# A change to a kernel

A Trainium2 kernel in raw Bass. Each change is traced through the code before it is run; then its result is given, and at the end why.

## The inputs

From the reference program:

~~~python
kernel_name = 'mk_lm_tower_d4_tok_ids512_r4_36b264'
~~~

The reference program's inputs, by name, type and shape:

~~~text
x: int32 [32, 128]
L0_tok_w: float32 [50257, 128]
L0_attn_ln1_w: float32 [4, 128]
L0_attn_ln1_b: float32 [4, 128]
L0_attn_ln2_w: float32 [4, 128]
L0_attn_ln2_b: float32 [4, 128]
L0_attn_s4_log_A_real: float32 [4, 2, 128, 32]
L0_attn_s4_A_imag: float32 [4, 2, 128, 32]
L0_attn_s4_C_re: float32 [4, 2, 128, 32]
L0_attn_s4_C_im: float32 [4, 2, 128, 32]
L0_attn_s4_log_dt: float32 [4, 2, 128]
L0_attn_s4_D: float32 [4, 2, 128]
L0_attn_s4_out_w: float32 [4, 2, 256, 128]
L0_attn_s4_out_b: float32 [4, 2, 256]
L0_attn_ff_w1: float32 [4, 1024, 128]
L0_attn_ff_b1: float32 [4, 1024]
L0_attn_ff_w2: float32 [4, 128, 512]
L0_attn_ff_b2: float32 [4, 128]
L0_ffn_ln1_g: float32 [128]
L0_ffn_ln1_b: float32 [128]
L0_ffn_wq: float32 [128, 128]
L0_ffn_wk: float32 [128, 128]
L0_ffn_wv: float32 [128, 128]
L0_ffn_wo: float32 [128, 128]
L0_ffn_ln2_g: float32 [128]
L0_ffn_ln2_b: float32 [128]
L0_ffn_wr: float32 [128, 64]
L0_ffn_w1: float32 [64, 128, 512]
L0_ffn_b1: float32 [64, 512]
L0_ffn_w2: float32 [64, 512, 128]
L0_ffn_b2: float32 [64, 128]
L1_attn_Wqkv: float32 [384, 128]
L1_attn_gamma: float32 [384]
L1_attn_beta: float32 [384]
L1_attn_Wproj: float32 [128, 128]
L1_attn_bproj: float32 [128]
L1_ffn_ln1_g: float32 [128]
L1_ffn_ln1_b: float32 [128]
L1_ffn_Wq: float32 [128, 128]
L1_ffn_bq: float32 [128]
L1_ffn_Wk: float32 [128, 128]
L1_ffn_bk: float32 [128]
L1_ffn_Wv: float32 [128, 128]
L1_ffn_bv: float32 [128]
L1_ffn_Wo: float32 [128, 128]
L1_ffn_bo: float32 [128]
L1_ffn_gate_W: float32 [128, 8]
L1_ffn_gate_b: float32 [8]
L1_ffn_W1: float32 [8, 128, 512]
L1_ffn_b1: float32 [8, 512]
L1_ffn_W2: float32 [8, 512, 128]
L1_ffn_b2: float32 [8, 128]
L2_attn_w_qkv: float32 [128, 384]
L2_attn_b_qkv: float32 [384]
L2_attn_w_out: float32 [128, 128]
L2_attn_b_out: float32 [128]
L2_ffn_Wg: float32 [128, 8]
L2_ffn_W1: float32 [8, 128, 128]
L2_ffn_b1: float32 [8, 128]
L2_ffn_W2: float32 [8, 128, 128]
L2_ffn_b2: float32 [8, 128]
L2_ffn_gamma: float32 [8, 128]
L2_ffn_beta: float32 [8, 128]
L3_attn_wq: float32 [128, 128]
L3_attn_bq: float32 [128]
L3_attn_wk: float32 [128, 128]
L3_attn_bk: float32 [128]
L3_attn_wv: float32 [128, 128]
L3_attn_bv: float32 [128]
L3_attn_wg: float32 [128, 128]
L3_attn_bg: float32 [128]
L3_ffn_gate_w: float32 [16, 128]
L3_ffn_re_w1: float32 [16, 128, 512]
L3_ffn_re_b1: float32 [16, 512]
L3_ffn_re_w2: float32 [16, 512, 128]
L3_ffn_re_b2: float32 [16, 128]
L3_ffn_se_w1: float32 [2, 128, 512]
L3_ffn_se_b1: float32 [2, 512]
L3_ffn_se_w2: float32 [2, 512, 128]
L3_ffn_se_b2: float32 [2, 128]
~~~

## The kernel

This version passes the check below. Parts that the changes do not touch are left out, as marked.

~~~python
from contextlib import ExitStack
import numpy as np
import concourse.bass as bass
from concourse import mybir
F32 = mybir.dt.float32
BF16 = mybir.dt.bfloat16
I32 = mybir.dt.int32
U32 = mybir.dt.uint32
ALU = mybir.AluOpType
ACT = mybir.ActivationFunctionType
AX_X = mybir.AxisListType.X
P = 128
B = 32
G = 4
NCH = B // G
W = G * P
# ... lines 17 to 41 left out
        sb = lambda name, shape, dt=F32: ctx.enter_context(nc.sbuf_tensor(name, shape, dt))
        self.h = sb("h", [P, B, P])
        self.x = sb("x", [P, B, P])
        self.ident = sb("ident", [P, P])
# ... lines 46 to 51 left out
    for rows, width in ((core.slots_in, P + 1), (core.returned, P)):
# ... lines 53 to 55 left out
class Stage:
# ... lines 57 to 66 left out
    def sb(self, name, shape, dt=F32):
        return self.ctx.enter_context(self.nc.sbuf_tensor(f"{self.name}_{name}", shape, dt))
    def ps(self, name, shape, dt=F32):
        return self.ctx.enter_context(self.nc.psum_tensor(f"{self.name}_{name}", shape, dt))
    def sem(self, name):
        self.sems.append(self.nc.alloc_semaphore(f"{self.name}_{name}"))
        return self.sems[-1]
def chunk(t, c):
    return t[:, bass.ds(c * G, G), :]
def flat(ap):
    return ap.rearrange("p a b -> p (a b)")
# ... lines 78 to 83 left out
            def _(sp):
                with nc.allow_non_contiguous_dma("token ids, one column per sequence"):
                    sp.dma_start(ids[:, :], ins["x"].rearrange("b s -> s b")).then_inc(ids_in, 16)
                sp.dma_start(core.ident[:, :], ins["ident"]).then_inc(const_in, 16)
                sp.wait_ge(const_in, 16)
                sp.wait_ge(ids_in, 16)
            @block.gpsimd
            def _(pool):
                nc.gpsimd.memset(core.zero[:, :], 0.0)
                nc.gpsimd.memset(core.neg_half[:, :], -0.5).then_inc(const_set, 1)
                pool.wait_ge(const_set, 1)
def stage_norm(core, name, src=None, dst=None, rows=None):
    src, dst = src or core.h, dst or core.x
# ... lines 97 to 106 left out
                def _(sp):
                    for k, row in enumerate(rows):
                        sp.dma_start(gain_bias[:, k, :], core.ins[row].partition_broadcast(P)).then_inc(rows_in, 16)
# ... lines 110 to 139 left out
            def _(pool):
                pool.wait_ge(var_done, 1)
                nc.gpsimd.tensor_tensor(rs[:, :], ve[:, :], core.neg_half[:, :], ALU.pow).then_inc(rstd_done, 1)
def s4_kernels(core, kf, ids, free):
    nc, ins = core.nc, core.ins
    N = NL * NS
    with Stage(core, "s4k") as st:
# ... lines 147 to 186 left out
        with nc.Block() as block:
            @block.gpsimd
            def _(pool):
                for b in range(B):
                    nc.gpsimd.indirect_dma_start(core.h[:, b, :], None, ins["L0_tok_w"],
                                                 bass.IndirectOffsetOnAxis(ids[:, b:b + 1], 0)).then_inc(rows_in, 16)
                pool.wait_ge(rows_in, 16 * B)
                pool.wait_ge(coef_done, 1)
                for n, layer in enumerate(range(NL - POOL_LAYERS, NL)):
                    if n:
                        pool.wait_ge(reduced, n)
                    multiply(nc.gpsimd, pool_rows, layer).then_inc(pool_mul, 1)
            @block.sync
            def _(sp):
                for k, name in enumerate(("s4_log_A_real", "s4_A_imag", "s4_C_re", "s4_C_im")):
                    sp.dma_start((raw[:, k - 1, :] if k else logs[:, 0:N]).rearrange("p (l n) -> p l n", n=NS),
                                 ins["L0_attn_" + name].rearrange("i j h n -> h (i j) n")).then_inc(raw_in, 16)
                sp.dma_start(dft[:, :, :], ins["dft"]).then_inc(raw_in, 16)
                with nc.allow_non_contiguous_dma("one value per channel and layer"):
                    sp.dma_start(logs[:, N:N + NL], ins["L0_attn_s4_log_dt"].rearrange("i j h -> h (i j)")).then_inc(raw_in, 16)
                    sp.dma_start(skip[:, :], ins["L0_attn_s4_D"].rearrange("i j h -> h (i j)")).then_inc(raw_in, 16)
                sp.wait_ge(raw_in, 16 * 7)
                start_zeroing(core, sp)
            @block.scalar
            def _(act):
                act.wait_ge(arg_done, 1)
                nc.scalar.activation(flat(trig[:, :, :]), flat(red[:, :, :]), ACT.Sin).then_inc(trig_done, 1)
                for g in range(NL // G):
                    act.wait_ge(tr_done, G * (g + 1))
                    nc.scalar.copy(chunk(ker_t, g), chunk(ps_t, g)).then_inc(trc_done, 1)
                    act.wait_ge(dft_done, g + 1)
                    for m in range(3):
                        nc.scalar.copy(chunk(kf[:, m], g), ps_f[:, g, m, :].rearrange("p (l n) -> p l n", n=P)).then_inc(kf_done, 1)
                act.wait_ge(kf_done, 3 * NL // G)
            @block.vector
            def _(dve):
                steps = [0]
                def then(*made):
                    made[-1].then_inc(chain, 1)
                    steps[0] += 1
                    dve.wait_ge(chain, steps[0])
# ... lines 228 to 298 left out
                src = ang[:, :, :]
                for c in (c1, c2, c3):
                    then(nc.vector.scalar_tensor_tensor(out=red[:, :, :], in0=turns[:, :, :], scalar=-c, in1=src,
                                                        op0=ALU.mult, op1=ALU.add))
                    src = red[:, :, :]
# ... lines 304 to 368 left out
            def _(pe):
                pe.wait_ge(raw_in, 16 * 7)
                for g in range(NL // G):
                    for layer in range(G * g, G * g + G):
                        pe.wait_ge(ker_done, layer + 1)
                        nc.tensor.transpose(ps_t[:, layer, :], ker[:, layer, :], core.ident[:, :]).then_inc(tr_done, 1)
# ... lines 375 to 380 left out
    def __init__(self, core, st, name=""):
        self.nc, self.core = core.nc, core
# ... lines 383 to 385 left out
        self.turn = st.sb(name + "turn", [P, 1])
# ... lines 387 to 463 left out
            def _(dve):
                dve.wait_ge(weights_in, 16 * (8 + DEPTH))
                nc.vector.tensor_scalar(out_w[:, :, 0:P], out_w[:, :, 0:P], 0.5, None, ALU.mult).then_inc(halved, 1)
                nc.vector.tensor_scalar(out_b[:, :, 0:P], out_b[:, :, 0:P], 0.5, None, ALU.mult).then_inc(halved, 1)
                dve.wait_ge(halved, 2)
# ... lines 469 to 474 left out
            def _(sp):
                for d in range(DEPTH):
                    ff.load(sp, d)
            @block.tensor
            def _(pe):
                for d in range(DEPTH):
                    s4.tensor(pe, d)
                    ff.tensor(pe, d)
            @block.scalar
            def _(act):
                for d in range(DEPTH):
                    s4.scalar(act, d)
                    ff.scalar(act, d)
            @block.gpsimd
            def _(pool):
                for d in range(DEPTH):
                    s4.gpsimd(pool, d)
                    ff.gpsimd(pool, d)
            @block.vector
            def _(dve):
                for d in range(DEPTH):
                    s4.vector(dve, d)
                    ff.vector(dve, d)
                dve.wait_ge(ff.res_done, NCH * DEPTH)
S4_STEPS = 2 * NCH
def late(i, n, before=0):
# ... lines 501 to 503 left out
        self.nc, self.core, self.u, self.dft, self.kf = core.nc, core, u, dft, kf
# ... lines 505 to 517 left out
        nc, base = self.nc, S4_STEPS * d
# ... lines 519 to 531 left out
        nc, base = self.nc, S4_STEPS * d
# ... lines 533 to 543 left out
        nc, base = self.nc, S4_STEPS * d
# ... lines 545 to 582 left out
        base = S4_STEPS * d
# ... lines 584 to 593 left out
        base = S4_STEPS * d
# ... lines 595 to 641 left out
        nc, base, norm = self.nc, S4_STEPS * d, self.norm
# ... lines 643 to 661 left out
        nc, base = self.nc, S4_STEPS * d
# ... lines 663 to 683 left out
class FeedForward:
    def __init__(self, core, st, u, norm_cols, b1, b2, ps_u, ps_t, ps_o):
        self.nc, self.core, self.u, self.norm_cols, self.b1, self.b2 = core.nc, core, u, norm_cols, b1, b2
# ... lines 687 to 692 left out
        self.xn = st.sb("xn", [P, 2, G, P])
        self.xt = st.sb("xt", [P, 2, W])
# ... lines 695 to 710 left out
        nc, core, base = self.nc, self.core, NCH * d
# ... lines 712 to 735 left out
    def scale(self, dve, d, i):
        base = NCH * d
        if base + i >= 2:
            dve.wait_ge(self.tr_done, base + i - 1)
        self.norm.scale(dve, self.xn[:, i % 2, :, :], chunk(self.core.x, i), base + i, i % 2).then_inc(self.normed, 1)
    def vector(self, dve, d):
        nc, core, base = self.nc, self.core, NCH * d
# ... lines 743 to 795 left out
        base = NCH * d
# ... lines 797 to 803 left out
        nc, base = self.nc, NCH * d
# ... lines 805 to 818 left out
    def transpose(self, pe, d, i):
        base = NCH * d
        pe.wait_ge(self.normed, base + i + 1)
        if base + i >= 2:
            pe.wait_ge(self.xt_done, base + i - 1)
        if i < 2:
            pe.wait_ge(self.s4.gelu_done, S4_STEPS * (d + 1) - 1 + i)
        for g in range(G):
            last = self.nc.tensor.transpose(self.ps_t[:, i % 2, P * g:P * g + P], self.xn[:, i % 2, g, :],
                                            self.core.ident[:, :])
        last.then_inc(self.tr_done, 1)
    def tensor(self, pe, d):
        nc, base = self.nc, NCH * d
# ... lines 832 to 873 left out
class Attention:
    def __init__(self, core, name, src, wq, wk, wv, softmax, scale, wo=None, bq=None, bk=None, bv=None, bo=None,
                 affine=None, wg=None, bg=None, dst=None, sums=None, norm=None):
        self.norm_to, self.norm_rows = norm or (None, ())
        self.dst, self.sums = dst, sums
        self.core, self.name, self.src = core, name, src
# ... lines 880 to 883 left out
    def run(self):
        core, nc, ins = self.core, self.core.nc, self.core.ins
        softmax, src = self.softmax, self.src
        NU = 2 * B
        with Stage(core, self.name) as st:
# ... lines 889 to 896 left out
            xt, qt, kt = (st.sb(n, [P, 2, W]) for n in ("xt", "qt", "kt"))
# ... lines 898 to 911 left out
            ps_p = st.ps("ps_p", [P, 2, 512])
# ... lines 913 to 924 left out
            with nc.Block() as block:
                @block.sync
                def _(sp):
# ... lines 928 to 932 left out
                    with nc.allow_non_contiguous_dma("one value per feature"):
                        for n in col_names:
                            sp.dma_start(col[n], ins[n].unsqueeze(1)).then_inc(sem["w_in"], 16)
                    for n in row_names:
                        sp.dma_start(row[n], ins[n].unsqueeze(0).partition_broadcast(P)).then_inc(sem["w_in"], 16)
# ... lines 938 to 941 left out
                def _(pe):
# ... lines 943 to 951 left out
                    def project_q(c):
                        pe.wait_ge(sem["xt"], c + 1)
# ... lines 954 to 959 left out
                        mm(ps_m[:, 1, :], w[self.wq][:, :], xt[:, c % 2, :], start=True, stop=True).then_inc(sem["q_mm"], 1)
                    def project_k(c):
                        mm(ps_m[:, 0, :], w[self.wk][:, :], xt[:, c % 2, :], start=True, stop=True).then_inc(sem["k_mm"], 1)
# ... lines 963 to 1052 left out
                def _(act):
                    act.wait_ge(sem["w_in"], 16 * loads)
                    def copy_xt(c):
# ... lines 1056 to 1060 left out
                        if self.affine:
                            nc.scalar.activation(xt[:, c % 2, :], ps_m[:, 0, :], ACT.Identity, bias=col[self.affine[1]],
                                                 scale=col[self.affine[0]]).then_inc(sem["xt"], 1)
                        else:
                            nc.scalar.copy(xt[:, c % 2, :], ps_m[:, 0, :]).then_inc(sem["xt"], 1)
                    def copy_q(c, what, bank, bias, to, is_stationary):
# ... lines 1067 to 1075 left out
                        else:
                            nc.scalar.copy(to[:, c % 2, :], ps_m[:, bank, :]).then_inc(sem[what], 1)
# ... lines 1078 to 1085 left out
                    def copy_pt(n):
# ... lines 1087 to 1089 left out
                        nc.scalar.copy(flat(pt[:, n % 2, :, :]), ps_p[:, n % 2, :]).then_inc(sem["pt"], 1)
                    def copy_ot(c):
# ... lines 1092 to 1094 left out
                        nc.scalar.copy(ot[:, c % 2, :], ps_m[:, 0, :]).then_inc(sem["ot"], 1)
# ... lines 1096 to 1123 left out
                def _(pool):
# ... lines 1125 to 1131 left out
                    for b in range(B):
                        c = b // G
                        if b % G == 0:
                            pool.wait_ge(sem["k" if softmax else "q"], c + 1)
                            if self.bo:
                                pool.wait_ge(sem["x_tr"], c + 1)
                                nc.gpsimd.tensor_tensor(chunk(core.x, c), chunk(core.x, c),
                                                        row[self.bo].broadcast_to((P, G, P)), ALU.add).then_inc(sem["bo"], 1)
# ... lines 1140 to 1157 left out
                def _(dve):
# ... lines 1159 to 1184 left out
                    def shift(n):
# ... lines 1186 to 1190 left out
                        tt(shifted[:, n % 2, :, :], bank4(ps_s[:, n % 2, :]),
                           mx[:, n % 2, :].unsqueeze(2).broadcast_to((P, UNIT, P)),
                           ALU.subtract).then_inc(sem["score_read"], 1)
# ... lines 1194 to 1240 left out
                    for n in range(NU + lag):
# ... lines 1242 to 1259 left out
                        if self.norm_to is not None and n < NU and c >= 2:
# ... lines 1261 to 1264 left out
                    if self.norm_to is not None:
# ... lines 1266 to 1268 left out
                    if self.norm_to is not None:
# ... lines 1270 to 1281 left out
BS = 256
BT = BS // P
C_L0 = 2 * (B * P * 2 // 64)
assert C_L0 == BS
def blocks_of(experts, k):
    return (B * P * k + experts * (BS - 1)) // BS
# ... lines 1288 to 1313 stand in the diff
        self.gates = st.sb("gates", [P, B, k])
        self.to = st.sb("to", [P, B, k], I32)
        self.tags = st.sb("tags", [P, B, k])
        self.blocks = blocks_of(experts, k)
        self.block_expert = st.sb("block_expert", [P, self.blocks], I32)
def stage_route(core, name, r, xt, x_rows, gate_w, gate_b=None, over="probs", gate="share", capacity=None,
                scatter=True):
    nc, ins, E, K = core.nc, core.ins, r.experts, r.k
    cols = B * E
    nbank = -(-cols // 512)
    width = min(cols, 512)
    with Stage(core, name) as st:
        w = st.sb("w", [P, E])
# ... lines 1327 to 1333 stand in the diff
        top, idx = st.sb("top", [P, B, 8]), st.sb("idx", [P, B, 8], U32)
# ... lines 1335 to 1349 stand in the diff
            @block.sync
            def _(sp):
                sp.dma_start(w[:, :], gate_w).then_inc(sem["in"], 16)
                sp.dma_start(iota[:, :, :], ins["iota_row"].unsqueeze(1)).then_inc(sem["in"], 16)
                sp.dma_start(tri[:, :], ins["tri"]).then_inc(sem["in"], 16)
                sp.dma_start(token[:, :], ins["token"]).then_inc(sem["in"], 16)
                if gate_b is not None:
                    sp.dma_start(bias[:, :, :], gate_b.unsqueeze(0).partition_broadcast(P)).then_inc(sem["in"], 16)
# ... lines 1358 to 1378 stand in the diff
                if gate == "softmax":
                    act.wait_ge(sem["keyed"], 1)
                    nc.scalar.activation(flat(topk[:, :, :]), flat(topm[:, :, :]), ACT.Exp).then_inc(sem["keyed_exp"], 1)
                if sc:
                    for b in range(B):
                        sc.scalar(act, b)
            @block.vector
            def _(dve):
                made = [0]
                def then(*i):
                    i[-1].then_inc(sem["chain"], 1)
                    made[0] += 1
                    dve.wait_ge(sem["chain"], made[0])
# ... lines 1392 to 1398 stand in the diff
                dve.wait_ge(sem["mm"], 1)
                got = ps_l[:, :, 0:width].rearrange("p n (b e) -> p (n b) e", e=E)
                if gate_b is not None:
                    then(tt(lg[:, :, :], got, bias[:, :, :].broadcast_to((P, B, E)), ALU.add))
                else:
                    then(nc.vector.tensor_copy(lg[:, :, :], got))
                if over == "probs":
                    then(nc.vector.tensor_reduce(mx[:, :], lg[:, :, :], AX_X, ALU.max))
                    tt(lg[:, :, :], lg[:, :, :], per_tile(mx), ALU.subtract).then_inc(sem["sub"], 1)
# ... lines 1408 to 1413 left out
                    values = lg
                for b in range(B):
                    i = nc.vector.max(top[:, b, :], values[:, b, :])
                then(i)
                for b in range(B):
# ... lines 1419 to 1424 stand in the diff
                    if gate == "softmax":
                        tt(topm[:, :, :], top[:, :, 0:K], top[:, :, 0:1].broadcast_to((P, B, K)),
                           ALU.subtract).then_inc(sem["keyed"], 1)
                        dve.wait_ge(sem["keyed_exp"], 1)
                    else:
                        then(nc.vector.tensor_copy(topk[:, :, :], top[:, :, 0:K]))
# ... lines 1431 to 1454 stand in the diff
                    then(ts(nb[:, :], nb[:, :], magic, None, ALU.add))
                    then(ts(nb[:, :], nb[:, :], magic, None, ALU.subtract))
                    then(nc.vector.tensor_tensor_scan(end[:, :], nb[:, :], nb[:, :], 0.0, ALU.add, ALU.bypass))
                    then(tt(start[:, 0, :], end[:, :], nb[:, :], ALU.subtract))
                    then(ts(start[:, 0, :], start[:, 0, :], float(BS), None, ALU.mult))
                    nblk = r.blocks
                    then(tt(past[:, :, :], end[:, :].unsqueeze(1).broadcast_to((P, nblk, E)),
                            iota[:, 0, 0:nblk].unsqueeze(2).broadcast_to((P, nblk, E)), ALU.is_le))
                    then(nc.vector.tensor_reduce(which[:, :], past[:, :, :], AX_X, ALU.add))
                    then(ts(which[:, :], which[:, :], float(E - 1), None, ALU.min))
                    then(nc.vector.tensor_copy(r.block_expert[:, :], which[:, :]))
                    then(tt(pos[:, :, :], before, start[:, :, :].broadcast_to((P, B, E)), ALU.add))
                else:
                    then(nc.vector.tensor_copy(pos[:, :, :], before))
                for k in range(K):
                    then(tt(picked[:, :, :], pos[:, :, :], oh[:, k, :, :], ALU.mult))
                    then(nc.vector.tensor_reduce(posk[:, :, k], picked[:, :, :], AX_X, ALU.add))
                if capacity is None:
                    then(nc.vector.tensor_copy(r.to[:, :, :], posk[:, :, :]))
                else:
                    then(ts(drop[:, :, :], posk[:, :, :], float(capacity), None, ALU.is_ge))
                    then(ts(posk[:, :, :], posk[:, :, :], float(capacity - 1), None, ALU.min))
                    then(nc.vector.scalar_tensor_tensor(out=slot[:, :, :], in0=idxf[:, :, :], scalar=float(capacity),
                                                        in1=posk[:, :, :], op0=ALU.mult, op1=ALU.add))
                    then(ts(spare[:, :, :], slot[:, :, :], float(SLOTS), None, ALU.subtract))
                    then(tt(spare[:, :, :], spare[:, :, :], drop[:, :, :], ALU.mult))
                    then(tt(slot[:, :, :], slot[:, :, :], spare[:, :, :], ALU.subtract))
# ... lines 1482 to 1489 left out
            def _(pool):
                pool.wait_ge(sem["placed"], 1)
                if sc:
                    sc.gpsimd(pool)
class Scatter:
    STAGED = 4
    def __init__(self, core, st, r, x_rows):
        self.core, self.nc, self.r, self.x_rows = core, core.nc, r, x_rows
        self.staged = st.sb("staged", [P, self.STAGED, r.k, P + 1])
        self.copied, self.tagged = st.sem("copied"), st.sem("tagged")
# ... lines 1500 to 1503 left out
    def scalar(self, act, b):
        K = self.r.k
        self.free(act, b)
        self.nc.scalar.copy(self.staged[:, b % self.STAGED, :, 0:P],
                            self.x_rows[:, b:b + 1, :].broadcast_to((P, K, P))).then_inc(self.copied, 1)
# ... lines 1509 to 1511 left out
    def gpsimd(self, pool):
        K = self.r.k
        pool.wait_ge(self.core.zeroed, 32)
        for b in range(B):
            pool.wait_ge(self.copied, b + 1)
# ... lines 1517 to 1521 left out
        for wrote in self.wrote:
            pool.wait_ge(wrote, 16 * K * B // self.STAGED)
# ... lines 1524 to 1533 left out
def stage_experts(core, name, r, blocks, packed, rows_in, func, grouped, norm=False):
    nc, ins = core.nc, core.ins
    F = 2 * P + 1
    M = packed.shape[2] // F
    with Stage(core, name) as st:
# ... lines 1539 to 1546 left out
        xt, mid = st.sb("xt", [P, 2, BS]), st.sb("mid", [P, 2, M, BS])
# ... lines 1548 to 1562 left out
        per = 3
# ... lines 1564 to 1567 left out
        with nc.Block() as block:
# ... lines 1569 to 1586 left out
            def _(pe):
                def turn(g, k):
                    pe.wait_ge(loaded[k], 16 * per * (g // RING + 1))
                    if late(g, 2):
                        pe.wait_ge(x_t, g - 1)
                    for t in range(BT):
                        last = nc.tensor.transpose(ps_t[:, k % 2, P * t:P * t + P], xin[:, k, t, 0:P], core.ident[:, :])
                    last.then_inc(x_tr, 1)
# ... lines 1595 to 1626 left out
            def _(act):
                def copy_x(g, k):
# ... lines 1629 to 1631 left out
                    nc.scalar.copy(xt[:, k % 2, :], ps_t[:, k % 2, 0:BS]).then_inc(x_t, 1)
# ... lines 1633 to 1739 left out
def stage_combine(core, name, r, add=None, out=None):
    nc, K = core.nc, r.k
    per = G * K
    with Stage(core, name) as st:
        R = 4
        y = st.sb("y", [P, R, K, G, P])
        got = [st.sem(f"got{k}") for k in range(R)]
        added, used, normed, stored = (st.sem(n) for n in ("added", "used", "normed", "stored"))
        norm = Norm(core, st) if out is None else None
        with nc.Block() as block:
            @block.sync
            def _(sp):
                for c in range(NCH):
                    if c >= R:
                        sp.wait_ge(used, per * (c - R + 1))
                    for k in range(K):
                        rows = core.returned[(k * NCH + c) * W:(k * NCH + c) * W + W, :]
                        sp.dma_start(y[:, c % R, k, :, :], rows.rearrange("(g p) d -> p g d", p=P)).then_inc(got[c % R], 16)
            if out is not None:
                @block.scalar
                def _(act):
                    for c in range(NCH):
                        act.wait_ge(used, per * (c + 1))
                        act.dma_start(out[G * c:G * c + G].rearrange("b s d -> s b d"), chunk(core.h, c)).then_inc(stored, 16)
                    act.wait_ge(stored, 16 * NCH)
# ... lines 1765 to 1781 stand in the diff
                            dve.wait_ge(used, per * c + G * k)
                        for g in range(G):
                            b = G * c + g
                            nc.vector.scalar_tensor_tensor(out=core.h[:, b, :], in0=y[:, c % R, k, g, :],
                                                           scalar=r.gates[:, b, k:k + 1], in1=core.h[:, b, :],
                                                           op0=ALU.mult, op1=ALU.add).then_inc(used, 1)
                    if norm:
                        if c:
                            scale(c - 1)
                        dve.wait_ge(used, per * (c + 1))
                        norm.statistics(dve, chunk(core.h, c), c, c % 2)
                dve.wait_ge(used, B * K)
# ... lines 1794 to 1796 left out
def stage_l0_ffn(core, xn):
    nc, ins = core.nc, core.ins
    with Stage(core, "l0f") as st:
        Attention(core, "l0f_att", xn, "L0_ffn_wq", "L0_ffn_wk", "L0_ffn_wv", True, HD ** -0.5, wo="L0_ffn_wo",
                  affine=("L0_ffn_ln1_g", "L0_ffn_ln1_b"), norm=(xn, ("L0_ffn_ln2_g", "L0_ffn_ln2_b"))).run()
# ... lines 1802 to 1808 stand in the diff
def stage_l1_ffn(core):
    nc, ins = core.nc, core.ins
    with Stage(core, "l1f") as st:
        t = st.sb("t", [P, B, P])
        Attention(core, "l1f_att", core.x, "L1_ffn_Wq", "L1_ffn_Wk", "L1_ffn_Wv", True, HD ** -0.5, wo="L1_ffn_Wo",
                  bq="L1_ffn_bq", bk="L1_ffn_bk", bv="L1_ffn_bv", bo="L1_ffn_bo",
                  norm=(t, ("L1_ffn_ln1_g", "L1_ffn_ln1_b"))).run()
# ... lines 1816 to 1822 stand in the diff
def stage_l2_ffn(core):
    nc, ins = core.nc, core.ins
    with Stage(core, "l2f") as st:
# ... lines 1826 to 1832 stand in the diff
def stage_shared(core, name, r, xt, w1, b1, w2, b2, experts):
    nc, ins, S = core.nc, core.ins, experts
    M = w1.shape[2] // P
    with Stage(core, name) as st:
        w1s, w2s = st.sb("w1", [P, S, M * P]), st.sb("w2", [P, S, M, P])
        b1s, b2s = st.sb("b1", [P, S, M]), st.sb("b2", [P, S, P])
        mid = st.sb("mid", [P, 2, M, W])
        ps_u, ps_o = st.ps("ps_u", [P, 4, 512]), st.ps("ps_o", [P, 2, 512])
        loaded, up, acted, down, added, scaled = (st.sem(n) for n in ("loaded", "up", "acted", "down", "added", "scaled"))
        sc = Scatter(core, st, r, core.x)
        N = NCH
        with nc.Block() as block:
            @block.gpsimd
            def _(pool):
                sc.gpsimd(pool)
            @block.sync
            def _(sp):
                sp.dma_start(w1s[:, :, :], w1.rearrange("s p f -> p s f")).then_inc(loaded, 16)
                sp.dma_start(w2s[:, :, :, :], w2.rearrange("s (m p) d -> p s m d", p=P)).then_inc(loaded, 16)
                sp.dma_start(b1s[:, :, :], b1.rearrange("s p m -> p s m")).then_inc(loaded, 16)
                sp.dma_start(b2s[:, :, :], b2.partition_broadcast(P)).then_inc(loaded, 16)
                sp.wait_ge(loaded, 64)
            @block.tensor
            def _(pe):
# ... lines 1857 to 1864 left out
                def second(n):
                    c, s = n // S, n % S
                    pe.wait_ge(acted, M * (n + 1))
                    if n >= 2:
                        pe.wait_ge(added, n - 1)
# ... lines 1870 to 1893 left out
            def _(dve):
# ... lines 1895 to 1900 left out
                for c in range(NCH):
                    last = tt(chunk(core.h, c), chunk(core.h, c), b2s[:, 0:1, :].broadcast_to((P, G, P)), ALU.add)
                last.then_inc(scaled, 1)
                dve.wait_ge(scaled, 3)
                for n in range(S * N):
# ... lines 1906 to 1909 left out
                    if n:
                        dve.wait_ge(added, n)
                    nc.vector.scalar_tensor_tensor(out=chunk(core.h, c), in0=bank4(ps_o[:, n % 2, :]), scalar=1.0 / S,
                                                   in1=chunk(core.h, c), op0=ALU.mult, op1=ALU.add).then_inc(added, 1)
                dve.wait_ge(added, S * N)
def stage_l3_ffn(core, out):
    nc, ins = core.nc, core.ins
    with Stage(core, "l3f") as st:
# ... lines 1918 to 1924 stand in the diff
        stage_experts(core, "l3f_ex", r, r.blocks, ins["L3_ffn_packed"], ins["L3_ffn_rows"], ACT.Gelu, True)
        stage_combine(core, "l3f_co", r, out=out)
MAGIC = float(1.5 * 2 ** 23)
TIE_UP = float(2.0 ** -22)
def stage_l1_attn(core):
    nc, ins = core.nc, core.ins
    T = B * P
    with Stage(core, "l1a") as st:
        spikes = st.sb("spikes", [P, 3, T], BF16)
        tie_up = st.sb("tie_up", [P, 1])
        with Stage(core, "l1p") as s1:
# ... lines 1936 to 1939 left out
            half = s1.sb("half", [P, 2, W])
            big = s1.sb("big", [P, 2, W])
            stats, mv = s1.sb("stats", [P, 3, NCH, 6]), s1.sb("mv", [P, 3, 2])
            ve, rs, scale, shift = (s1.sb(n, [P, 3]) for n in ("ve", "rs", "scale", "shift"))
            ps_t, ps_m = s1.ps("ps_t", [P, 2, 512]), s1.ps("ps_m", [P, 2, 3, 512])
            sem = {n: s1.sem(n) for n in ("in", "set", "tr", "half", "big", "xs", "mm", "read", "stats", "aggr", "var",
                                          "rstd", "affine", "nhalf", "nbig", "spike")}
            with nc.Block() as block:
                @block.sync
                def _(sp):
                    sp.dma_start(w[:, :], ins["L1_attn_WqkvT"]).then_inc(sem["in"], 16)
                    with nc.allow_non_contiguous_dma("one value per feature"):
                        for k, n in enumerate(("L1_attn_gamma", "L1_attn_beta")):
                            sp.dma_start(gamma_beta[:, k, :], ins[n].rearrange("(m p) -> p m", p=P)).then_inc(sem["in"], 16)
                    sp.wait_ge(sem["in"], 48)
                @block.tensor
                def _(pe):
                    def turn(c):
                        if c >= 2:
                            pe.wait_ge(sem["half"], c - 1)
                        for g in range(G):
                            last = nc.tensor.transpose(ps_t[:, c % 2, P * g:P * g + P], core.x[:, G * c + g, :], core.ident[:, :])
                        last.then_inc(sem["tr"], 1)
# ... lines 1963 to 1977 left out
                def _(act):
# ... lines 1979 to 1985 left out
                    for c in range(NCH):
# ... lines 1987 to 1989 left out
                        nc.scalar.copy(qkv[:, :, W * c:W * c + W], ps_m[:, c % 2, :, :]).then_inc(sem["read"], 1)
# ... lines 1991 to 1997 left out
                def _(pool):
                    pool.wait_ge(sem["var"], 1)
                    nc.gpsimd.tensor_tensor(rs[:, :], ve[:, :], core.neg_half[:, 0:3], ALU.pow).then_inc(sem["rstd"], 1)
                @block.vector
                def _(dve):
                    tt, ts = nc.vector.tensor_tensor, nc.vector.tensor_scalar
                    nc.vector.memset(tie_up[:, :], TIE_UP).then_inc(sem["set"], 1)
                    def spike_x(c):
# ... lines 2006 to 2008 left out
                        ts(xs[:, W * c:W * c + W], big[:, c % 2, :], MAGIC, None, ALU.subtract).then_inc(sem["xs"], 1)
# ... lines 2010 to 2029 left out
                    tt(shift[:, :], gamma_beta[:, 1, :], shift[:, :], ALU.subtract).then_inc(sem["aggr"], 1)
                    dve.wait_ge(sem["aggr"], 4)
                    ts(shift[:, :], shift[:, :], TIE_UP, None, ALU.add).then_inc(sem["affine"], 1)
                    for n in range(3 * NCH):
# ... lines 2034 to 2038 left out
                        ts(spikes[:, m, W * c:W * c + W], one, MAGIC, None, ALU.subtract).then_inc(sem["spike"], 1)
                    dve.wait_ge(sem["spike"], 3 * NCH)
        with Stage(core, "l1s") as s2:
# ... lines 2042 to 2056 left out
            with nc.Block() as block:
                @block.sync
                def _(sp):
                    sp.dma_start(wp[:, :], ins["L1_attn_WprojT"]).then_inc(sem["in"], 16)
                    sp.dma_start(bias[:, :, :], ins["L1_attn_bproj"].unsqueeze(0).partition_broadcast(P)).then_inc(sem["in"], 16)
                    sp.dma_start(head_mask[:, :], ins["head_mask"]).then_inc(sem["in"], 16)
                    sp.wait_ge(sem["in"], 48)
# ... lines 2064 to 2069 left out
                def _(pool):
                    pool.wait_ge(sem["set"], 2)
                    pool.wait_ge(sem["in"], 48)
                    for b in range(B):
# ... lines 2074 to 2076 left out
                        if b % G == 0:
                            c = b // G
                            nc.gpsimd.tensor_tensor(chunk(core.h, c), chunk(core.h, c),
                                                    bias[:, :, :].broadcast_to((P, G, P)), ALU.add).then_inc(sem["hb"], 1)
# ... lines 2081 to 2145 left out
                def _(act):
                    for n in range(NU + 3):
# ... lines 2148 to 2156 left out
                        if k == 1 and n < NU and c + 1 < NCH or n == 0:
# ... lines 2158 to 2161 left out
                            nc.scalar.copy(flat(v[:, nxt % 2, :, :]), ps_v[:, 0, 0:W]).then_inc(sem["v"], 1)
                        if k == 5 and c >= 1:
# ... lines 2164 to 2166 left out
                            nc.scalar.copy(ot[:, (c - 1) % 2, :], ps_m[:, 0, :]).then_inc(sem["ot"], 1)
                    act.wait_ge(sem["o_tr"], NCH)
                    act.wait_ge(sem["mm"], NCH - 2)
                    nc.scalar.copy(ot[:, (NCH - 1) % 2, :], ps_m[:, 0, :]).then_inc(sem["ot"], 1)
                @block.vector
                def _(dve):
# ... lines 2173 to 2175 left out
                    nc.vector.tensor_copy(ident_bf[:, :], core.ident[:, :]).then_inc(sem["set"], 1)
# ... lines 2177 to 2186 left out
                    def spike_o(b):
# ... lines 2188 to 2193 left out
                        ts(o[:, c % 2, b % G, :], obig[:, b % 2, :], MAGIC, None, ALU.subtract).then_inc(sem["o"], 1)
# ... lines 2195 to 2240 left out
                def _(dve):
                    nc.vector.memset(acc[:, :, :], 0.0)
                    nc.vector.memset(weight[:, :], 1.0).then_inc(ready, 1)
                    dve.wait_ge(ready, 1)
                    nc.vector.tensor_copy(go[:, :], weight[:, :]).then_inc(ready, 1)
                    dve.wait_ge(ready, 2)
# ... lines 2247 to 2253 left out
def l2_level_end(core, acc, z, ws, weight, go):
    nc = core.nc
    with Stage(core, "l2e") as st:
# ... lines 2257 to 2259 left out
        ps = st.ps("ps", [P, 512])
        log_done, chain, total_done, all_done = (st.sem(n) for n in ("log_done", "chain", "total_done", "all_done"))
        with nc.Block() as block:
            @block.scalar
            def _(act):
                nc.scalar.activation(logz[:, :, :], z[:, :, :], ACT.Ln).then_inc(log_done, 1)
            @block.tensor
            def _(pe):
                pe.wait_ge(total_done, 1)
                nc.tensor.matmul(ps[:, 0:1], ones[:, :], total[:, :], start=True, stop=True).then_inc(all_done, 1)
            @block.vector
            def _(dve):
                made = [0]
                def then(*i):
                    i[-1].then_inc(chain, 1)
                    made[0] += 1
                    dve.wait_ge(chain, made[0])
# ... lines 2277 to 2285 left out
                nc.vector.tensor_reduce(total[:, :], flat(ent[:, :, :]), AX_X, ALU.add).then_inc(total_done, 1)
# ... lines 2287 to 2291 left out
def l2_out(core, acc):
    nc, ins = core.nc, core.ins
    with Stage(core, "l2o") as st:
# ... lines 2295 to 2297 left out
        loaded, turned, copied, mm, biased, added = (st.sem(n) for n in ("loaded", "turned", "copied", "mm", "biased", "added"))
        norm, normed = Norm(core, st), st.sem("normed")
        with nc.Block() as block:
            @block.sync
            def _(sp):
                sp.dma_start(w[:, :], ins["L2_attn_w_out"]).then_inc(loaded, 16)
                sp.dma_start(bias[:, :, :], ins["L2_attn_b_out"].unsqueeze(0).partition_broadcast(P)).then_inc(loaded, 16)
                sp.wait_ge(loaded, 32)
            @block.tensor
            def _(pe):
                def turn(c):
                    if c >= 2:
                        pe.wait_ge(copied, c - 1)
                    for g in range(G):
                        last = nc.tensor.transpose(ps_t[:, c % 2, P * g:P * g + P], acc[:, G * c + g, :], core.ident[:, :])
                    last.then_inc(turned, 1)
                turn(0)
                pe.wait_ge(loaded, 32)
                for c in range(NCH):
                    if c + 1 < NCH:
                        turn(c + 1)
                    pe.wait_ge(copied, c + 1)
                    if c >= 2:
                        pe.wait_ge(added, c - 1)
# ... lines 2322 to 2326 left out
            def _(act):
                for c in range(NCH):
                    act.wait_ge(turned, c + 1)
                    if c >= 2:
                        act.wait_ge(mm, c - 1)
                    nc.scalar.copy(at[:, c % 2, :], ps_t[:, c % 2, :]).then_inc(copied, 1)
            @block.gpsimd
            def _(pool):
                pool.wait_ge(loaded, 32)
                for c in range(NCH):
                    nc.gpsimd.tensor_tensor(chunk(core.h, c), chunk(core.h, c), bias[:, :, :].broadcast_to((P, G, P)),
                                            ALU.add).then_inc(biased, 1)
                    if c:
                        norm.rstd(pool, c - 1, (c - 1) % 2)
                norm.rstd(pool, NCH - 1, (NCH - 1) % 2)
            @block.vector
            def _(dve):
                def scale(c):
                    norm.scale(dve, chunk(core.x, c), chunk(core.h, c), c, c % 2).then_inc(normed, 1)
                for c in range(NCH):
                    dve.wait_ge(mm, c + 1)
                    dve.wait_ge(biased, c + 1)
                    nc.vector.tensor_tensor(chunk(core.h, c), bank4(ps_o[:, c % 2, :]), chunk(core.h, c), ALU.add).then_inc(added, 1)
                    dve.wait_ge(added, c + 1)
# ... lines 2351 to 2361 left out
        core = Core(nc, ctx, ins)
# ... lines 2363 to 2383 left out
def host_layout(inputs):
# ... lines 2385 to 2402 left out
    for layer, w1, b1, w2, rows in (("L0_ffn", "w1", "b1", "w2", ("b2",)), ("L1_ffn", "W1", "b1", "W2", ("b2",)),
# ... lines 2404 to 2406 left out
        E = w1.shape[0]
# ... lines 2408 to 2436 left out
~~~

## The check

Each version is built for the chip and then run in the instruction-level simulator with its race detector on. The run must end, and the outputs must be finite and agree with the reference within bounds. A version can fail by a data race, a semaphore race, a deadlock, NaN or inf, wrong values, a read of memory that it has not written, or a refusal by the build. The simulator fills memory that was never written with NaN and refuses most reads of bytes that still belong to an earlier tile.

## Change 1, to the kernel above

~~~diff
--- before.py
+++ after.py
@@ -1288,26 +1288,6 @@
 MAX_K = 4
 TAG = 2 * MAX_K * B * P
 SLOTS = max(64, blocks_of(8, 1), blocks_of(8, 2), blocks_of(16, 4)) * BS
-def stage_transpose(core, name, src, dst):
-    nc = core.nc
-    with Stage(core, name) as st:
-        ps = st.ps("ps", [P, 2, 512])
-        turned, copied = st.sem("turned"), st.sem("copied")
-        with nc.Block() as block:
-            @block.tensor
-            def _(pe):
-                for c in range(NCH):
-                    if c >= 2:
-                        pe.wait_ge(copied, c - 1)
-                    for g in range(G):
-                        last = nc.tensor.transpose(ps[:, c % 2, P * g:P * g + P], src[:, G * c + g, :], core.ident[:, :])
-                    last.then_inc(turned, 1)
-            @block.scalar
-            def _(act):
-                for c in range(NCH):
-                    act.wait_ge(turned, c + 1)
-                    nc.scalar.copy(dst[:, W * c:W * c + W], ps[:, c % 2, :]).then_inc(copied, 1)
-                act.wait_ge(copied, NCH)
 class Routing:
     def __init__(self, core, st, experts, k, layer):
         self.experts, self.k, self.tag = experts, k, TAG * (layer + 1)
@@ -1327,7 +1307,7 @@
         bias = st.sb("bias", [P, 1, E])
         iota = st.sb("iota", [P, 1, P])
         token = st.sb("token", [P, B])
-        tri, tri_bf = st.sb("tri", [P, P]), st.sb("tri_bf", [P, P], BF16)
+        tri, after_bf = st.sb("tri", [P, P]), st.sb("after_bf", [P, P], BF16)
         ones_bf = st.sb("ones_bf", [P, P], BF16)
         lg, pr = st.sb("lg", [P, B, E]), st.sb("pr", [P, B, E])
         mx, z, rz = (st.sb(n, [P, B]) for n in ("mx", "z", "rz"))
@@ -1335,15 +1315,16 @@
         idxf = st.sb("idxf", [P, B, K])
         topk, topm = st.sb("topk", [P, B, K]), st.sb("topm", [P, B, K])
         oh = st.sb("oh", [P, K, B, E], BF16)
-        cnt, cum = st.sb("cnt", [P, B, E], BF16), st.sb("cum", [P, B + 1, E], BF16)
+        cnt, cum = st.sb("cnt", [P, E, B], BF16), st.sb("cum", [P, E, B], BF16)
+        run, base = st.sb("run", [P, E, B]), st.sb("base", [P, E])
         pos, picked = st.sb("pos", [P, B, E]), st.sb("picked", [P, B, E])
         posk, slot = st.sb("posk", [P, B, K]), st.sb("slot", [P, B, K])
         drop, spare = st.sb("drop", [P, B, K]), st.sb("spare", [P, B, K])
         nb, end, start = st.sb("nb", [P, E]), st.sb("end", [P, E]), st.sb("start", [P, 1, E])
         past, which = st.sb("past", [P, r.blocks, E]), st.sb("which", [P, r.blocks])
-        ps_l, ps_p = st.ps("ps_l", [P, nbank, 512]), st.ps("ps_p", [P, nbank, 512])
+        ps_l, ps_p = st.ps("ps_l", [P, nbank, 512]), st.ps("ps_p", [P, max(nbank, 2), 512])
         sem = {n: st.sem(n) for n in ("in", "mm", "sub", "exp", "chain", "counted", "pos", "placed", "keyed",
-                                      "keyed_exp")}
+                                      "keyed_exp", "x_turned", "x_copied")}
         loads = 4 + (gate_b is not None)
         sc = Scatter(core, st, r, x_rows) if scatter else None
         with nc.Block() as block:
@@ -1358,21 +1339,34 @@
                 sp.wait_ge(sem["in"], 16 * loads)
             @block.tensor
             def _(pe):
+                per = width // E
+                def turn(c):
+                    for g in range(G):
+                        last = nc.tensor.transpose(ps_p[:, c % 2, P * g:P * g + P], x_rows[:, G * c + g, :], core.ident[:, :])
+                    last.then_inc(sem["x_turned"], 1)
+                turn(0)
+                turn(1)
                 pe.wait_ge(sem["in"], 16 * loads)
-                per = width // E
-                for b in range(B):
-                    last = nc.tensor.matmul(ps_l[:, b // per, E * (b % per):E * (b % per) + E], xt[:, P * b:P * b + P],
-                                            w[:, :], start=True, stop=True)
+                for c in range(NCH):
+                    pe.wait_ge(sem["x_copied"], c + 1)
+                    for b in range(G * c, G * c + G):
+                        last = nc.tensor.matmul(ps_l[:, b // per, E * (b % per):E * (b % per) + E], xt[:, P * b:P * b + P],
+                                                w[:, :], start=True, stop=True)
+                    if c + 2 < NCH:
+                        turn(c + 2)
                 last.then_inc(sem["mm"], 1)
                 pe.wait_ge(sem["counted"], 1)
                 cnt_f, cum_f = flat(cnt[:, :, :]), flat(cum[:, :, :])
                 for n in range(nbank):
                     s = slice(width * n, width * n + width)
-                    nc.tensor.matmul(ps_p[:, n, 0:width], tri_bf[:, :], cnt_f[:, s], start=True, stop=False)
+                    nc.tensor.matmul(ps_p[:, n, 0:width], after_bf[:, :], cnt_f[:, s], start=True, stop=False)
                     nc.tensor.matmul(ps_p[:, n, 0:width], ones_bf[:, :], cum_f[:, s], start=False, stop=True)
-                nc.tensor.matmul(ps_l[:, 0, 0:E], ones_bf[:, :], cum[:, B, :], start=True, stop=True).then_inc(sem["pos"], 1)
+                nc.tensor.matmul(ps_l[:, 0, 0:E], ones_bf[:, :], cum[:, :, B - 1], start=True, stop=True).then_inc(sem["pos"], 1)
             @block.scalar
             def _(act):
+                for c in range(NCH):
+                    act.wait_ge(sem["x_turned"], c + 1)
+                    nc.scalar.copy(xt[:, W * c:W * c + W], ps_p[:, c % 2, :]).then_inc(sem["x_copied"], 1)
                 if over == "probs":
                     act.wait_ge(sem["sub"], 1)
                     nc.scalar.activation(flat(pr[:, :, :]), flat(lg[:, :, :]), ACT.Exp).then_inc(sem["exp"], 1)
@@ -1392,7 +1386,7 @@
                 tt, ts = nc.vector.tensor_tensor, nc.vector.tensor_scalar
                 per_tile = lambda a: a[:, :].unsqueeze(2).broadcast_to((P, B, E))
                 dve.wait_ge(sem["in"], 16 * loads)
-                nc.vector.tensor_copy(tri_bf[:, :], tri[:, :])
+                ts(after_bf[:, :], tri[:, :], 1.0, None, ALU.subtract)
                 nc.vector.memset(ones_bf[:, :], 1.0)
                 for k in range(K):
                     ts(r.tags[:, :, k], token[:, :], float(k * B * P - r.tag), None, ALU.add)
@@ -1419,6 +1413,23 @@
                     i = nc.vector.max_index(idx[:, b, :], top[:, b, :], values[:, b, :])
                 then(i)
                 nc.vector.tensor_copy(idxf[:, :, :], idx[:, :, 0:K])
+                for k in range(K):
+                    i = tt(oh[:, k, :, :], iota[:, :, 0:E].broadcast_to((P, B, E)),
+                           idxf[:, :, k:k + 1].broadcast_to((P, B, E)), ALU.is_equal)
+                then(i)
+                by_tile = lambda t: t[:, :, :].rearrange("p e b -> p b e")
+                counts = oh[:, 0, :, :]
+                for k in range(1, K):
+                    then(tt(by_tile(cnt), counts, oh[:, k, :, :], ALU.add))
+                    counts = by_tile(cnt)
+                if K == 1:
+                    then(nc.vector.tensor_copy(by_tile(cnt), counts))
+                then(nc.vector.tensor_tensor_scan(flat(run[:, :, :]), flat(cnt[:, :, :]), flat(cnt[:, :, :]), 0.0,
+                                                  ALU.add, ALU.bypass))
+                then(nc.vector.memset(base[:, 0:1], 0.0),
+                     nc.vector.tensor_copy(base[:, 1:E], run[:, 0:E - 1, B - 1]))
+                tt(cum[:, :, :], run[:, :, :], base[:, :].unsqueeze(2).broadcast_to((P, E, B)),
+                   ALU.subtract).then_inc(sem["counted"], 1)
                 if gate == "value":
                     then(nc.vector.tensor_copy(r.gates[:, :, :], top[:, :, 0:K]))
                 else:
@@ -1431,24 +1442,9 @@
                     then(nc.vector.tensor_reduce(z[:, :], topk[:, :, :], AX_X, ALU.add))
                     then(nc.vector.reciprocal(rz[:, :], z[:, :]))
                     then(tt(r.gates[:, :, :], topk[:, :, :], rz[:, :].unsqueeze(2).broadcast_to((P, B, K)), ALU.mult))
-                for k in range(K):
-                    i = tt(oh[:, k, :, :], iota[:, :, 0:E].broadcast_to((P, B, E)),
-                           idxf[:, :, k:k + 1].broadcast_to((P, B, E)), ALU.is_equal)
-                then(i)
-                counts = oh[:, 0, :, :]
-                for k in range(1, K):
-                    then(tt(cnt[:, :, :], counts, oh[:, k, :, :], ALU.add))
-                    counts = cnt[:, :, :]
-                if K == 1:
-                    then(nc.vector.tensor_copy(cnt[:, :, :], counts))
-                then(nc.vector.memset(cum[:, 0, :], 0.0))
-                for b in range(B):
-                    if b == B - 1:
-                        tt(cum[:, b + 1, :], cum[:, b, :], cnt[:, b, :], ALU.add).then_inc(sem["counted"], 1)
-                    else:
-                        then(tt(cum[:, b + 1, :], cum[:, b, :], cnt[:, b, :], ALU.add))
                 dve.wait_ge(sem["pos"], 1)
-                before = ps_p[:, :, 0:width].rearrange("p n (b e) -> p (n b) e", e=E)
+                before = flat(ps_p[:, 0:nbank, 0:width]).rearrange("p (e b) -> p b e", b=B) if nbank > 1 else \
+                    ps_p[:, 0, 0:width].rearrange("p (e b) -> p b e", b=B)
                 if capacity is None:
                     magic = float(1.5 * 2 ** 23)
                     then(ts(nb[:, :], ps_l[:, 0, 0:E], 1.0 / BS, (BS - 1.0) / BS - (BS - 1.0) / (2 * BS), ALU.mult, ALU.add))
@@ -1765,17 +1761,19 @@
             if norm:
                 @block.gpsimd
                 def _(pool):
+                    if add is not None:
+                        for c in range(NCH):
+                            nc.gpsimd.tensor_tensor(chunk(core.h, c), chunk(core.h, c), chunk(add, c),
+                                                    ALU.add).then_inc(added, 1)
                     for c in range(NCH):
                         norm.rstd(pool, c, c % 2)
             @block.vector
             def _(dve):
-                if add is not None:
-                    for c in range(NCH):
-                        nc.vector.tensor_tensor(chunk(core.h, c), chunk(core.h, c), chunk(add, c), ALU.add).then_inc(added, 1)
-                    dve.wait_ge(added, NCH)
                 def scale(c):
                     norm.scale(dve, chunk(core.x, c), chunk(core.h, c), c, c % 2).then_inc(normed, 1)
                 for c in range(NCH):
+                    if add is not None:
+                        dve.wait_ge(added, c + 1)
                     dve.wait_ge(got[c % R], 16 * K * (c // R + 1))
                     for k in range(K):
                         if k:
@@ -1802,7 +1800,6 @@
         r = Routing(core, st, 64, 2, 0)
         with Stage(core, "l0f_xt") as st2:
             xt = st2.sb("xt", [P, B * P])
-            stage_transpose(core, "l0f_tr", xn, xt)
             stage_route(core, "l0f_rt", r, xt, xn, ins["L0_ffn_wr"], capacity=C_L0)
         stage_experts(core, "l0f_ex", r, 64, ins["L0_ffn_packed"], ins["L0_ffn_rows"], ACT.Gelu_apprx_tanh, False)
         stage_combine(core, "l0f_co", r, add=core.x)
@@ -1816,7 +1813,6 @@
         r = Routing(core, st, 8, 1, 1)
         with Stage(core, "l1f_xt") as st2:
             xt = st2.sb("xt", [P, B * P])
-            stage_transpose(core, "l1f_tr", t, xt)
             stage_route(core, "l1f_rt", r, xt, t, ins["L1_ffn_gate_W"], ins["L1_ffn_gate_b"], gate="value")
         stage_experts(core, "l1f_ex", r, r.blocks, ins["L1_ffn_packed"], ins["L1_ffn_rows"], ACT.Gelu_apprx_tanh, True)
         stage_combine(core, "l1f_co", r)
@@ -1826,7 +1822,6 @@
         r = Routing(core, st, 8, 2, 2)
         with Stage(core, "l2f_xt") as st2:
             xt = st2.sb("xt", [P, B * P])
-            stage_transpose(core, "l2f_tr", core.x, xt)
             stage_route(core, "l2f_rt", r, xt, core.x, ins["L2_ffn_Wg"], over="logits", gate="softmax")
         stage_experts(core, "l2f_ex", r, r.blocks, ins["L2_ffn_packed"], ins["L2_ffn_rows"], ACT.Relu, True, norm=True)
         stage_combine(core, "l2f_co", r)
@@ -1918,7 +1913,6 @@
         r = Routing(core, st, 16, 4, 3)
         with Stage(core, "l3f_xt") as st2:
             xt = st2.sb("xt", [P, B * P])
-            stage_transpose(core, "l3f_tr", core.x, xt)
             stage_route(core, "l3f_rt", r, xt, core.x, ins["L3_ffn_gate_wT"], gate="softmax", scatter=False)
             stage_shared(core, "l3f_sh", r, xt, ins["L3_ffn_se_w1"], ins["L3_ffn_se_b1"], ins["L3_ffn_se_w2"],
                          ins["L3_ffn_se_b2"], 2)
~~~

### Trace

1. Hunks in order.
 - 1288: deletes `stage_transpose` with its PSUM `ps` and semaphores `turned`, `copied`.
 - 1327/1335: `tri_bf` becomes `after_bf`; `cnt` and `cum` become [P,E,B] bf16; `run` and `base` (fp32) are added; `ps_p` gets max(nbank,2) banks; semaphores `x_turned`, `x_copied` are added.
 - 1358: PE transposes `x_rows` through `ps_p`, interleaved with the gate matmuls; ACT copies into `xt`; the count matmuls use `after_bf` and the new `cum`.
 - 1392: `after_bf` = tri − 1.
 - 1419/1431: one-hot and counting move up, directly behind the `idxf` copy; the chain over 32 tiles becomes one scan; `before` reads (e b) columns.
 - 1765: the `add` in `stage_combine` moves from DVE to Pool.
 - The last four remove the calls of `stage_transpose`.

2. PSUM space. For E=64, cols=2048 and nbank=4, so `ps_l` 4 + `ps_p` 4 = 8 banks, as before. For E=8, width=256 and nbank=1: 1+2=3. For E=16, width=512: 1+2=3. All fit the 8 banks.

3. Do PE and ACT meet in one `ps_p` bank? `turn(0)` writes bank 0 and `turn(1)` bank 1. ACT waits `x_turned` 1 and copies bank 0. PE at c=0 waits `x_copied` 1, then does the matmuls of tiles 0–3 and `turn(2)` into bank 0, already read. At c=3 it waits 4, then `turn(5)` writes bank 1, whose last reader was copy 3. At c=5 `turn(7)` is issued; c=6 and c=7 only wait 7 and 8. After 8 every ACT read is over, so the count matmuls may write `ps_p`. No wait is circular: copy c needs turn c, which needs copy c−2.

4. Does `xt` hold its data before use? The matmuls for tiles 4c..4c+3 read `xt` columns 512c..512c+511, written by copy c, and `pe.wait_ge(sem["x_copied"], c + 1)` precedes them. `stage_shared` comes after the route block, whose PE stream waited for all eight copies. The removed wait `copied, NCH` is replaced by that.

5. Is the counting algebra kept? Old: tri·cnt + ones·(exclusive cum). New: (tri−1)·cnt + ones·(exclusive cum + cnt). The two are equal whatever triangle `tri` holds. The scan runs over e-major, b-minor; `base[e] = run[e-1, B-1]` removes the earlier experts, leaving the inclusive count within e. `run` is at most 32·4=128 in fp32 and `cum` at most 32, exact in bf16; −1 and 0 are exact too. The total `cum[:, :, B - 1]` matches the old `cum[:, B, :]`.

6. Is the layout of `before` right? For E=64 the four banks are full at width 512, so the flattened column is 32e+b, as in `flat(cnt)`. For nbank 1 the same holds within one bank. The result [P,B,E] agrees with `pos`. Only one input of that `tt` is in PSUM, and the other, `start`, is in SBUF.

7. DVE, line by line in the moved block. Before it: `then(i)` after the `max_index` loop, so `idx` is complete. Next comes
 `nc.vector.tensor_copy(idxf[:, :, :], idx[:, :, 0:K])`
 with no `then` and no increment. The hunk shows the very next instruction, at k=0, as
 `i = tt(oh[:, k, :, :], iota..., idxf[:, :, k:k + 1].broadcast_to(...), ALU.is_equal)`.
 It reads `idxf`. What orders this read behind the copy's write?

8. The last wait on DVE before the read is that of `then(i)` for `max_index`; its count covers instructions before the copy, not the copy. The next `then(i)` stands after the one-hot loop and comes too late. With K=1 the read follows the copy at once; with K=4 the k=0 read does. Before the change the gate branch lay between: for "value", `then(nc.vector.tensor_copy(r.gates...))`; otherwise several `then` calls up to `r.gates`. The chain wait there fell behind the copy and, the queue being FIFO, covered it. The move has removed that cover.

9. Does issue order on one engine suffice? The Trainium skill's page "VectorE: DVE Perf Modes" says that the flush after each op does not make a same-engine read-after-write safe, and reports stale reads with no semaphore between two consecutive ops. The kernel follows that rule elsewhere: `dve.wait_ge(halved, 2)`, `dve.wait_ge(ready, 1)` before reading a memset, and `then` around each dependent step. So the `idxf` write and read are unordered. This occurs in every one of the four routes, the first being L0 with K=2.

10. Remaining DVE links. The `cnt` adds are each in `then`; for K=4 the in-place input is the same access pattern as the output. `run` is in `then`. `then(memset, copy)` increments on the later instruction, and FIFO order covers the memset of `base[:, 0:1]`. The `cum` write carries `counted`, which PE awaits; `after_bf` and `ones_bf` are older in the same queue. The PE overwrite of `ps_l[:, 0, 0:E]` follows `counted`, itself behind the chained read `got`. These close.

11. `stage_combine`. Pool adds chunk c and raises `added`; DVE waits `added` c+1 before it touches h chunk c. `scale(c-1)` writes `core.x` chunk c−1 after that, so Pool's read of x chunk c−1 is over. Pool issues all 8 adds before `norm.rstd`, and none waits on DVE. Operands are in SBUF, legal for Pool. In L3 `norm` is None, but `add` is None too. No cycle.

12. SBUF growth is about 8.4 KiB for L0 (`run` 8192 bytes, `base` 256); the full total cannot be formed from the printed lines.

13. Weighing. One fault stands: the unsemaphored read of `idxf` straight after its write on DVE, present on every route regardless of schedule. Arithmetic, banks and waits elsewhere hold. Should the simulator execute the queue in order, the values would be right, yet the race detector should report the pair first. The forecast is a data race on `idxf` in the L0 route.

Verdict before the run: it fails with a data race (chance of passing: 7 in 100).

### Result

The version failed with a data race.

~~~text
RaceCondition: Single-core race (core 0)
READ(l0f_rt_idxf) without proper synchronization with prior op WRITE(l0f_rt_idxf) which is DVE instruction #2576, but this READ is only synchronized with DVE instructions through #2575.
Prior Instruction I-10215 : DVE TensorCopy wait:S[l0f_rt_chain]>=7 out=[dt.float32@l0f_rt_idxf_set:[[64, 128], [1, 64]]] in=[dt.uint32@l0f_rt_idx_set:[[256, 128], [8, 32], [1, 2]]] 
Current Instruction I-10216 : DVE TensorTensor out=[dt.bfloat16@l0f_rt_oh_set:[[4096, 128], [1, 2048]]] in=[dt.float32@l0f_rt_iota_set:[[128, 128], [0, 32], [1, 64]], dt.float32@l0f_rt_idxf_set:[[64, 128], [2, 32], [0, 64]]] op=AluOpType.is_equal 
~~~

## Trying a fix

Steps 7 to 9 found this fault. The write is I-10215, DVE instruction #2576, the `idxf` copy; the read is I-10216, the first one-hot `tt`, covered only through #2575. A repair has to put a chain increment on the copy and a wait before the loop; wrapping the copy in `then` supplies both.

~~~diff
--- before.py
+++ after.py
@@ -1413,5 +1413,5 @@
                     i = nc.vector.max_index(idx[:, b, :], top[:, b, :], values[:, b, :])
                 then(i)
-                nc.vector.tensor_copy(idxf[:, :, :], idx[:, :, 0:K])
+                then(nc.vector.tensor_copy(idxf[:, :, :], idx[:, :, 0:K]))
                 for k in range(K):
                     i = tt(oh[:, k, :, :], iota[:, :, 0:E].broadcast_to((P, B, E)),
~~~

`then` raises `chain` on the copy and makes DVE wait for it, so every one-hot read follows the write on all four routes. Its counter is local and nothing else printed waits on `chain`, so no other count shifts, and no space is added. The remaining risk is a second fault that the stop hid: the `ps_p` reuse, the layout of `before`, the rearranged views or the adds moved to Pool. Steps 3 to 6, 10 and 11 found those in order. Chance of passing: 77 in 100.

The patched version passed the check.

The run confirms the patch for the simulator; the patched version was not run on a chip. It cures the fault: the read now waits for the write, with no more order than that needs. It takes back no part of the change. "so no other count shifts" is loose for `chain`: each later wait on it rises by one, matched by the new increment. "A repair has to put a chain increment on the copy" is too strict: an increment on a later VectorE instruction, waited for before the loop, would cover the copy too, as those of the gate branch did. The printed lines show no second place to mend.

## Why change 1 failed

The deciding rule is in the message and in the Trainium skill's "VectorE: DVE Perf Modes": the DRAIN does not make a same-engine read-after-write safe, and stale reads were measured between consecutive DVE ops. A chip could therefore read stale `idxf` and mis-route tokens; not run for this pair. Before the change the copy was equally bare, but the `then` calls of the gate branch, which stood between, covered it.

The trace in hindsight. Steps 7 to 9 decided it. The message confirms the bare copy and the wait that stops short of it; the lost cover of the gate branch follows from the diff.

Step 12 is false: "about 8.4 KiB". `run` 8192 plus `base` 256 is 8448 bytes, 8.25 KiB, and `cum` shrinks by 128, leaving 8320.

Step 3, "c=6 and c=7 only wait 7 and 8", is false: they also issue the matmuls of tiles 24 to 31.

The patched version's pass settles, for the simulator, the doubts over space, `ps_p` reuse, the count layout and the Pool adds, though no run tested any of these hunks alone. Step 11 touches `norm.rstd`, whose body is left out. No second fault showed.

To carry over. When a block of dependent VectorE instructions is moved up, check for each input whether a semaphore wait that covers its write still precedes the first read; a bare copy may have been covered only by waits in the code that formerly stood between.
